# A change to a kernel

A Trainium2 kernel in raw Bass. Each change is traced through the code before it is run; then its result is given, and at the end why.

## The inputs

From the reference program:

~~~python
kernel_name = 'mk_conv_seq_d2_conv_nchw512_8b27bb'
~~~

The reference program's inputs, by name, type and shape:

~~~text
x: float32 [1, 512, 64, 64]
L0_conv_gn_w: float32 [512]
L0_conv_gn_b: float32 [512]
L0_conv_wq: float32 [512, 512]
L0_conv_bq: float32 [512]
L0_conv_wk: float32 [512, 512]
L0_conv_bk: float32 [512]
L0_conv_wv: float32 [512, 512]
L0_conv_bv: float32 [512]
L0_conv_wo: float32 [512, 512]
L0_conv_bo: float32 [512]
L1_conv_w_qkv: float32 [1536, 512]
L1_conv_w_dw: float32 [1536, 1, 5, 5]
L1_conv_w_pw: float32 [192, 8, 8]
L1_conv_w_proj: float32 [512, 1024]
L1_conv_bn_gamma: float32 [512]
L1_conv_bn_beta: float32 [512]
~~~

## The kernel

This version passes the check below. Parts that the changes do not touch are left out, as marked.

~~~python
from contextlib import ExitStack
import concourse.bass as bass
from concourse import mybir
F32 = mybir.dt.float32
F32R = mybir.dt.float32r
ALU = mybir.AluOpType
ACT = mybir.ActivationFunctionType
AX = mybir.AxisListType
P = 128
C = 512
IMG = 64
N = IMG * IMG
KC = C // P
BANK = 512
CHUNKS = N // BANK
GN_GROUP = 16
GN_EPS = 1e-6
HEADS = 16
HD = C // HEADS
SCALE = float(HD) ** -0.5
CREDIT = 8
def done(n):
    return n + CREDIT
class Scratch:
    def __init__(self, nc):
        self.qh = nc.dram_tensor("scratch_qh", (C, N), F32, kind="Internal").ap()
        self.ql = nc.dram_tensor("scratch_ql", (C, N), F32, kind="Internal").ap()
        self.kh = nc.dram_tensor("scratch_kh", (C, N), F32, kind="Internal").ap()
        self.kl = nc.dram_tensor("scratch_kl", (C, N), F32, kind="Internal").ap()
        self.num = nc.dram_tensor("scratch_num", (2, GROUPS, P, N), F32, kind="Internal").ap()
# ... lines 31 to 37 stand in the diff
            return ctx.enter_context(nc.sbuf_tensor(name, shape, dt))
        def sem(name):
            return ctx.enter_context(nc.semaphore(name))
        xs = sb("a_x", [P, KC, N])
        w = {r: sb(f"a_w{r}", [P, KC, C]) for r in "qkv"}
        par = sb("a_par", [P, KC, 4])
# ... lines 44 to 58 left out
        ps = [ctx.enter_context(nc.psum_tensor(f"a_ps{i}", [P, BANK], F32)) for i in range(8)]
# ... lines 60 to 79 left out
        def _(sp):
# ... lines 81 to 87 left out
            with sp.Fori(0, CHUNKS // 2) as i:
                for b in range(2):
                    n = i * 2 + b
                    for r, (hi_d, lo_d) in enumerate(((scr.qh, scr.ql), (scr.kh, scr.kl))):
# ... lines 92 to 99 left out
        def _(dve):
# ... lines 101 to 117 left out
            def affine(norm):
# ... lines 119 to 123 left out
                dve.tensor_tensor(spread[:], dev[:], mv[:, :, 1], ALU.add).then_inc(spread_ready, 1)
                dve.wait_ge(gsum, 2 * norm + 2)
                dve.tensor_scalar(var[:], ps[1][:, 0:KC], GN_EPS, None, ALU.add).then_inc(var_ready, 1)
# ... lines 127 to 130 left out
                link(dve.tensor_scalar(tmp[:], tmp[:], -0.5, 1.5, ALU.mult, ALU.add))
# ... lines 132 to 137 left out
            link(dve.tensor_tensor(mv[:, :, 0], tmp[:], aff[:, 0, 1, :], ALU.add))
# ... lines 139 to 142 left out
            for at in (slice(0, BANK), slice(BANK, N)):
                for k in range(KC):
                    dve.tensor_scalar(xs[:, k, at], xs[:, k, at], aff[:, 0, 0, k:k + 1],
                                      aff[:, 0, 1, k:k + 1], ALU.mult, ALU.add).then_inc(qn_ready, 1)
            with dve.Fori(0, CHUNKS // 2) as i:
                for b in range(2):
                    n = i * 2 + b
                    for m in range(8):
# ... lines 151 to 156 left out
                        dve.scalar_tensor_tensor(low[:, r, t, :], ps[g % 8][:], bias,
                                                 high[:, r, t, :].bitcast(F32), ALU.add,
                                                 ALU.subtract).then_inc(low_done, 1)
                    for t in range(4):
                        g = b * TILES + 8 + t
                        dve.wait_ge(mm_done, done(n * TILES + 8 + t + 1))
                        dve.tensor_tensor(v_tok[:, n * 4 + t, :], ps[g % 8][:], bv_rows[:],
                                          ALU.add).then_inc(v_done, 1)
        @block.scalar
        def _(act):
# ... lines 167 to 173 left out
            def normalise(n, b):
                for k in range(KC):
                    last = act.activation(vn[:, b, k, :], xs[:, k, bass.ds(n * BANK, BANK)], ACT.Identity,
                                          bias=aff[:, 1, 1, k:k + 1], scale=aff[:, 1, 0, k:k + 1])
                last.then_inc(vn_ready, 1)
            def pair(i, final):
# ... lines 180 to 195 left out
            with act.Fori(0, CHUNKS // 2 - 1) as i:
                pair(i, False)
            pair(CHUNKS // 2 - 1, True)
        @block.tensor
        def _(pe):
# ... lines 201 to 210 left out
            with pe.Fori(0, CHUNKS // 2) as i:
                for b in range(2):
                    n = i * 2 + b
                    for m in range(TILES):
# ... lines 215 to 223 left out
                        elif m >= 8:
                            pe.wait_ge(low_done, done(n * 8 + m - 8 + 1))
                        r, t = m // 4, m % 4
                        for k in range(KC):
                            if r == 0:
                                lhs, rhs = w["q"][:, k, t * P:(t + 1) * P], xs[:, k, bass.ds(n * BANK, BANK)]
                            elif r == 1:
# ... lines 231 to 235 left out
def stage_attention(nc, x, scr, v_tok, x1, x_in, ident_d):
    UNIT = 1024
    UNITS = N // UNIT
    KT = N // P
    PAIRS = KT // 2
    HS = 2 * KT
    OCT = 8
    OCTS = KT // OCT
    ADDS = 5
    SUMS = 3 * HD
# ... lines 246 to 252 stand in the diff
    TURNS = HEADS // HEADS_PER_TURN
    ALL = HEADS * UNITS
    PBUF = 2 * OCT
# ... lines 256 to 261 stand in the diff
            return ctx.enter_context(nc.sbuf_tensor(name, shape, dt))
        def pb(name, shape):
            return ctx.enter_context(nc.psum_tensor(name, shape, F32))
        def sem(name):
            return ctx.enter_context(nc.semaphore(name))
        kst = sb("b_kst", [P, 2, N], F32R)
        qst = sb("b_qst", [P, QBUF, UNIT], F32R)
# ... lines 269 to 271 left out
        ones = sb("b_ones", [P, 1])
        mx = sb("b_mx", [P, 2, QT, CHUNKS])
        mtop = sb("b_mtop", [P, QT])
        mhigh = sb("b_mhigh", [QT, P], F32R)
        mlow = sb("b_mlow", [QT, P], F32R)
        outn = sb("b_outn", [P, BANK])
# ... lines 278 to 286 stand in the diff
        v_in = sem("b_v_in")
        shift_in = sem("b_shift_in")
        scored = sem("b_scored")
        exped = sem("b_exped")
        times_v_done = sem("b_times_v_done")
        dve_added = sem("b_dve_added")
        pool_added = sem("b_pool_added")
        den_done = sem("b_den_done")
        max_mm = sem("b_max_mm")
        max_read = sem("b_max_read")
        top_ready = sem("b_top_ready")
        turned = sem("b_turned")
        shift_high = sem("b_shift_high")
        shift_low = sem("b_shift_low")
        out_read = sem("b_out_read")
        den_read = sem("b_den_read")
        out_stored = sem("b_out_stored")
        den_stored = sem("b_den_stored")
        counted = (*k_in, *q_in, v_in, shift_in, scored, exped, times_v_done, dve_added, pool_added,
                   den_done, max_mm, max_read, top_ready, turned, shift_high, shift_low, out_read, den_read, out_stored,
                   den_stored)
        heads = {n: a.rearrange("(h d) n -> h d n", d=HD) for n, a in
                 (("qh", scr.qh), ("ql", scr.ql), ("kh", scr.kh), ("kl", scr.kl))}
# ... lines 310 to 331 stand in the diff
            return isinstance(u, int) and u == n
        def back(bank, n, period):
            return next(d for d in range(1, period) if bank((n - d) % period) == bank(n))
        def units(i):
            for par in range(HEADS_PER_TURN):
                for c in range(UNITS):
                    head = i * HEADS_PER_TURN + par
                    yield head * UNITS + c, head, par, c
        @block.sync
        def _(sp):
            for s in counted:
                sp.sem_inc(s, MAX_CREDIT if s in (max_mm, max_read) else CREDIT)
            sp.dma_start(ident[:], ident_d).then_inc(consts, 16)
            def load_k(head, par):
                for row, name in ((0, "kh"), (HD, "kl"), (2 * HD, "kh")):
                    sp.dma_start(kst[row:row + HD, par, :].bitcast(F32), heads[name][head]).then_inc(k_in[par], 16)
            def load_q(head, c, b):
                for row, name in ((0, "qh"), (HD, "qh"), (2 * HD, "ql")):
                    sp.dma_start(qst[row:row + HD, b, :].bitcast(F32),
                                 heads[name][head, :, c * UNIT:(c + 1) * UNIT]).then_inc(q_in[b], 16)
            def load_shift(u, b):
                sp.wait_ge(shift_low, done(u + 1))
                for half, row in ((0, mhigh), (1, mlow)):
                    sp.dma_start(qst[SUMS + half:SUMS + half + 1, b, :].bitcast(F32).rearrange(
                        "o (t j) -> o t j", j=P),
                        row[:].bitcast(F32)).then_inc(shift_in, 16)
            def store(u, head, c):
                sp.wait_ge(out_read, done(u + 1))
                for half in (1, 0):
# ... lines 361 to 370 stand in the diff
                at = slice(part * UNIT, (part + 1) * UNIT)
                sp.dma_start(x1[:, :, at], x.rearrange("(k p) n -> p k n", p=P)[:, :, at]).then_inc(x_in, 16)
            load_k(0, 0)
            load_q(0, 0, 0)
            load_q(0, 1, 1)
            load_k(1, 1)
            load_q(0, 2, 2)
            load_shift(0, 0)
            def turn(i, first, final):
# ... lines 380 to 386 stand in the diff
                    if c == 0 and not (first and par == 0) and not (final and par == 1):
# ... lines 388 to 402 stand in the diff
                p = prob[:, b * OCT:(b + 1) * OCT, :]
                a_, b_ = sums[:, b, 0, :], sums[:, b, 1, :]
                pool.wait_ge(den_done, done(g - 1))
                pool.wait_ge(exped, done((g * OCT + 2) * 2))
                pool.tensor_tensor(a_, p[:, 0, :], p[:, 1, :], ALU.add).then_inc(pool_added, 1)
                for n, (acc, step) in enumerate(((a_, 2), (a_, 3), (b_, 6), (b_, 7))):
                    pool.wait_ge(pool_added, done(g * ADDS + n + 1))
                    pool.wait_ge(exped, done((g * OCT + step + 1) * 2))
                    if n == 2:
                        pool.wait_ge(dve_added, done(g + 1))
                    pool.tensor_tensor(acc, acc, p[:, step, :], ALU.add).then_inc(pool_added, 1)
            with pool.Fori(0, ALL * OCTS // 2) as j:
                for b in range(2):
                    eight_steps(j * 2 + b, b)
        def max_part(pair):
            n = (pair + EARLY) % PAIRS * PER_PAIR
# ... lines 419 to 436 stand in the diff
                pe.matmul(pscore[score_bank(hs)][:], kst[0:FULL, par, kt * P:(kt + 1) * P],
                          qst[0:FULL, b, at], start=True, stop=True).then_inc(scored, 1)
            def times_v(u, head, par, c, pair):
                if pair == 0:
                    pe.wait_ge(out_read, done(u))
                    if c == 0:
                        pe.wait_ge(v_in, done(head + 1))
                pe.wait_ge(exped, done(u * HS + (2 * pair + 2) * 2))
                for half in range(2):
                    for odd in range(2):
                        kt = 2 * pair + odd
                        row = (half * 2 + odd) * HD
                        mm = pe.matmul(pout[row:row + HD, :], vst[:, par, kt, :],
# ... lines 450 to 475 stand in the diff
                    behind = not (first and place == 0)
                    pe.wait_ge(shift_in, done((u + 1) * 32))
                    for pair in range(PAIRS):
                        ahead, products = max_part(pair)
                        target = place + ahead
                        if final and target >= TURN:
                            products = ()
                        t_par, t_buf = target // UNITS % 2, target % QBUF
                        if pair == PAIRS - EARLY and products:
# ... lines 485 to 494 stand in the diff
                                    times_v(u, head, par, c, old)
                                elif behind:
# ... lines 497 to 532 stand in the diff
            def unit(u, head, par, c, behind, values, shift):
                for kt in range(KT):
                    if kt % 2 == 0:
                        act.wait_ge(times_v_done, done(u * PAIRS + kt // 2 - PBUF // 2 + 1))
                    if kt % OCT == 0:
                        act.wait_ge(pool_added, done((u * OCTS + kt // OCT - 1) * ADDS))
                    for half in range(2):
                        hs = 2 * kt + half
                        act.wait_ge(scored, done(u * HS + hs + 1))
                        act.activation(prob[:, kt % PBUF, half * BANK:(half + 1) * BANK],
                                       pscore[score_bank(hs)][:], ACT.Exp,
# ... lines 544 to 600 stand in the diff
                    for pair in range(PAIRS):
                        ahead, products = max_part(pair)
                        if final and place + ahead >= TURN:
                            products = ()
                        shift = not (final and place == TURN - 1)
                        if pair == PAIRS - EARLY and shift:
                            top(u + 1, (place + 1) % 2)
                        for n in range(PER_PAIR):
                            if n == PER_PAIR - 1 and pair % (OCT // 2) == OCT // 2 - 1:
# ... lines 610 to 618 stand in the diff
def stage_output(nc, x1, x_in, chan_o, woT, ident_d, scr):
    R2 = 0.5 ** 0.5
    RING = 3
    WIDE = N // 2
    with ExitStack() as ctx:
        def sb(name, shape, dt=F32):
            return ctx.enter_context(nc.sbuf_tensor(name, shape, dt))
        def pb(name):
            return ctx.enter_context(nc.psum_tensor(name, [P, BANK], F32))
# ... lines 628 to 630 left out
        w_hi = sb("c_w_hi", [P, KC, C], F32R)
        w_lo = sb("c_w_lo", [P, KC, C], F32R)
        bo = sb("c_bo", [P, KC])
        bor = sb("c_bor", [P, KC])
        ident = sb("c_ident", [P, P])
        att = sb("c_att", [P, RING, KC, BANK])
# ... lines 637 to 643 stand in the diff
        sel = sb("c_sel", [P, CHUNKS, HEADS, HD], F32R)
        pinv = [pb(f"c_pinv{k}") for k in range(KC)]
        pout = [pb(f"c_pout{t}") for t in range(KC)]
        den_in = sem("c_den_in")
        ident_in = sem("c_ident_in")
        w_in = sem("c_w_in")
        att_in = [sem(f"c_att_in{r}") for r in range(RING)]
        chain = sem("c_chain")
# ... lines 652 to 658 left out
        att_high = sem("c_att_high")
        att_low = sem("c_att_low")
        bor_ready = sem("c_bor_ready")
        scaled = sem("c_scaled")
        mm_done = sem("c_mm_done")
        added = sem("c_added")
# ... lines 665 to 672 stand in the diff
                if n >= RING:
                    sp.wait_ge(att_low, n - RING + 1)
                for s, dst in ((0, att), (1, odd)):
                    sp.dma_start(dst[:, r, :, :], scr.att[s].rearrange("(k h) d n -> (h d) k n", k=KC)[
                        :, :, at]).then_inc(att_in[r], 16)
# ... lines 678 to 681 left out
        def _(pe):
# ... lines 683 to 693 left out
            for n in range(CHUNKS):
                if n + 1 < CHUNKS:
                    lay_out(n + 1)
                for t in range(KC):
# ... lines 698 to 707 left out
                    for k in range(KC):
                        mm = pe.matmul(pout[t][:], w_hi[:, k, t * P:(t + 1) * P], att_lo[:, n % 2, k, :],
                                       start=False, stop=(k == KC - 1))
                    mm.then_inc(mm_done, 1)
        @block.scalar
        def _(act):
            act.wait_ge(ident_in, 16)
            rows = ident[:].rearrange("p (h n) -> p n h", n=CHUNKS)
            for n in range(CHUNKS):
                act.activation(sel[:, n, :, :], rows[:, n, :].unsqueeze(2).to_broadcast([P, HEADS, HD]),
                               ACT.Copy).then_inc(selected, 1)
            act.wait_ge(w_in, 32)
            act.activation(w_hi[:], w[:], ACT.Copy).then_inc(w_high, 1)
# ... lines 721 to 723 left out
            def scale(half):
                for k in range(KC):
                    at = x1[:, k, half * WIDE:(half + 1) * WIDE]
                    act.activation(at, at, ACT.Identity, bias=bor[:, k:k + 1], scale=R2).then_inc(scaled, 1)
            scale(0)
            for n in range(CHUNKS):
# ... lines 730 to 732 left out
                act.activation(att_hi[:, n % 2, :, :], att[:, n % RING, :, :], ACT.Copy).then_inc(att_high, 1)
                if n == 1:
                    scale(1)
        @block.vector
        def _(dve):
            def quotients(n):
                r = n % RING
                dve.wait_ge(att_in[r], (n // RING + 1) * 32)
                dve.tensor_tensor(att[:, r, :, :], att[:, r, :, :], odd[:, r, :, :], ALU.add).then_inc(joined, 1)
                dve.wait_ge(joined, n + 1)
                for k in range(KC):
                    dve.wait_ge(spread, n * KC + k + 1)
                    dve.tensor_tensor(att[:, r, k, :], att[:, r, k, :], pinv[k][:], ALU.mult).then_inc(divided, 1)
            def low(n):
                dve.wait_ge(att_high, n + 1)
                if n >= 2:
# ... lines 749 to 761 stand in the diff
            dve.tensor_tensor(w_lo[:], w[:], w_hi[:].bitcast(F32), ALU.subtract).then_inc(w_split, 1)
            low(0)
            for n in range(CHUNKS):
                if n + 1 < CHUNKS:
                    quotients(n + 1)
                if n * BANK % WIDE == 0:
                    dve.wait_ge(scaled, (n * BANK // WIDE + 1) * KC)
                for t in range(KC):
# ... lines 770 to 773 left out
                    dve.scalar_tensor_tensor(at, pout[t][:], R2, at, ALU.mult, ALU.add).then_inc(added, 1)
GH = 8
ROLES = 3
GROUPS = C // P
# ... lines 778 to 780 left out
HPG = P // GH
EPS_ATT = 1e-15
def stage_linear(nc, w_all, dw_all, pw_all, mask_d, heads_d, ident_d, scr, x1):
# ... lines 784 to 787 left out
    SUB = BANK // P
    K, V, Q = range(ROLES)
    LAG = {K: 1, V: 1, Q: 3}
    RING = 4
    OUT_RING = 4
    BLK = P // 4
# ... lines 794 to 806 left out
    number, before, latest = {}, {}, {}
    for s in range(STEPS):
        for kind in "xc":
            for i in posts_at[s][kind]:
                parts = (("num", 0), ("den", 1)) if role_of(i) == Q else (("tr", 1 if kind == "x" else 0),)
                for what, bank in parts:
                    n = len(number)
                    number[kind, i, what] = n
                    before[n] = latest.get(bank)
                    latest[bank] = n
    final = {(kind, i): number[kind, i, "den" if role_of(i) == Q else "tr"] for kind, i in PIECES}
    v_order = [p for s in range(STEPS) for p in times_at[s]]
    v_number = {p: n for n, p in enumerate(v_order)}
    q_order = sorted((p for p in PIECES if role_of(p[1]) == Q), key=lambda p: number[(*p, "den")])
    q_number = {p: n for n, p in enumerate(q_order)}
# ... lines 822 to 825 left out
    with ExitStack() as ctx:
        def sb(name, shape, dt=F32):
            return ctx.enter_context(nc.sbuf_tensor(name, shape, dt))
        def pb(name):
            return ctx.enter_context(nc.psum_tensor(name, [P, BANK], F32))
# ... lines 831 to 840 left out
        piece = {kind: sb(f"d_piece_{kind}", [P, RING, BANK]) for kind in "cx"}
# ... lines 842 to 847 left out
        den = sb("d_den", [HPG, OUT_RING, BANK])
# ... lines 849 to 851 left out
        ident = sb("d_ident", [P, P])
        pmain, pvk = pb("d_pmain"), pb("d_pvk")
        pdw = [pb(f"d_pdw{i}") for i in range(4)]
        ppost = [pb(f"d_ppost{i}") for i in range(2)]
        consts = sem("d_consts")
# ... lines 857 to 874 left out
        def _(sp):
            for dst, src in ((mask, mask_d), (hmask, heads_d), (ident, ident_d)):
                sp.dma_start(dst[:], src).then_inc(consts, 16)
            for r in range(4):
                at = slice(r * BLK, (r + 1) * BLK)
                sp.dma_start(maskq[at, :], mask_d[at, at]).then_inc(consts, 16)
# ... lines 881 to 889 left out
            def store(kind, i):
                q, n, at = q_number[kind, i], chunk_of(kind, i), part_of(kind)
                r = q % OUT_RING
                sp.wait_ge(post_read, number[kind, i, "den"] + 1)
                sp.dma_start(scr.num[at, group_of(i), :, n * BANK:(n + 1) * BANK],
                             num[:, r, :]).then_inc(stored[r], 16)
                sp.dma_start(scr.den[at, group_of(i), :, n * BANK:(n + 1) * BANK],
                             den[:, r, :]).then_inc(stored[r], 16)
            load(0)
            load(1)
            for s in range(STEPS):
# ... lines 901 to 903 left out
                for kind in "xc":
                    for i in posts_at[s][kind]:
                        if role_of(i) == Q:
                            store(kind, i)
# ... lines 908 to 910 left out
        def _(pool):
            pool.wait_ge(consts, 16 * 7)
# ... lines 913 to 924 left out
            def blocks(g, kind):
                at = part_of(kind)
                pool.wait_ge(vk_read, g * 2 + at + 1)
                if g:
                    i = ((g - 1) * ROLES + Q) * CHUNKS + CHUNKS - 1
                    pool.wait_ge(post_done, number[kind, i, "den"] + 1)
# ... lines 931 to 943 left out
        def _(pe):
            pe.wait_ge(consts, 16 * 7)
            pe.wait_ge(zeroed, 6)
            def conv1(i):
# ... lines 948 to 953 left out
                for k in range(KC):
                    mm = pe.matmul(pmain[:], w[:, b, k, :], x1[:, k, n * BANK:(n + 1) * BANK],
                                   start=(k == 0), stop=(k == KC - 1))
                mm.then_inc(c_done, 1)
            def conv5(T):
# ... lines 959 to 963 left out
                for tap in range(TAPN):
                    dy, dx = tap // TAPS, tap % TAPS
                    for r in range(4):
                        rows = slice(r * BLK, (r + 1) * BLK)
                        for c in range(SUPER):
                            y = (ALONE + c) * ROWS + dy
                            mm = pe.matmul(pdw[r][c * BLK:(c + 1) * BLK, :].rearrange("p (r c) -> p r c", c=IMG),
                                           wtap[rows, b, tap, :], ypad[rows, b, y:y + ROWS, dx:dx + IMG],
                                           start=(tap == 0), stop=(tap == TAPN - 1))
                mm.then_inc(burst_done, 1)
# ... lines 974 to 983 left out
            def post(kind, i):
                pe.wait_ge(c_read if kind == "c" else x_read, i + 1)
                mine = piece[kind][:, i % RING, :]
# ... lines 987 to 999 left out
            def times_k(kind, i):
# ... lines 1001 to 1003 left out
                first, end = i % CHUNKS == 0, i % CHUNKS == CHUNKS - 1
                if first and v:
                    pe.wait_ge(vk_read, group_of(i) * 2 + at)
                for s in range(SUB):
                    mm = pe.matmul(pvk[:, 0:P + 1], tk[:, (at * CHUNKS + n) * SUB + s, :], tv[kind][:, i % 2, s, :],
                                   start=(first and s == 0), stop=(end and s == SUB - 1))
                mm.then_inc(vk_done, 1)
# ... lines 1011 to 1025 left out
        def _(act):
# ... lines 1027 to 1029 left out
            def slot(kind, i):
                if i >= RING:
                    act.wait_ge(post_done, final[kind, i - RING] + 1)
                return piece[kind][:, i % RING, :]
            def read_conv1(i):
# ... lines 1035 to 1041 left out
                act.activation(slot("c", i), pmain[:], func(i)).then_inc(c_read, 1)
# ... lines 1043 to 1049 left out
            def read_mix(i):
                T, n = i // CHUNKS, chunk_of("x", i)
                act.wait_ge(l_done, T * ALONE + n + 1)
                act.activation(slot("x", i), pdw[n][:], func(i)).then_inc(x_read, 1)
            def read_post(kind, i):
                n, at, group = chunk_of(kind, i), part_of(kind), group_of(i)
                role = role_of(i)
                if role == Q:
# ... lines 1058 to 1061 left out
                    act.activation(num[:, r, :], ppost[0][:], ACT.Copy).then_inc(post_read, 1)
                    act.wait_ge(post_done, number[kind, i, "den"] + 1)
                    act.activation(den[:, r, :], ppost[1][0:HPG, :], ACT.Copy, bias=EPS_ATT).then_inc(post_read, 1)
# ... lines 1065 to 1067 left out
                if role == K:
# ... lines 1069 to 1071 left out
                    first = (at * CHUNKS + n) * SUB
                    act.activation(tk[:, first:first + SUB, :], src, ACT.Copy).then_inc(post_read, 1)
                else:
# ... lines 1075 to 1079 left out
                    act.activation(tv[kind][:, i % 2, :, 0:P], src, ACT.Copy).then_inc(post_read, 1)
            def read_vk(kind, i):
# ... lines 1082 to 1085 left out
                act.activation(vks[:], pvk[:, 0:P + 1], ACT.Copy).then_inc(vk_read, 1)
# ... lines 1087 to 1102 left out
        def _(dve):
# ... lines 1104 to 1107 left out
            for T in range(TILES):
# ... lines 1109 to 1114 left out
                for tap in range(TAPN):
                    dy, dx = tap // TAPS, tap % TAPS
                    src = ypad[:, b, dy:dy + ALONE * ROWS, dx:dx + IMG]
                    if tap == 0:
                        add = dve.tensor_scalar(acc, src, dw[:, b, tap:tap + 1], None, ALU.mult)
                    else:
                        dve.wait_ge(dlink, T * TAPN + tap)
                        add = dve.scalar_tensor_tensor(acc, src, dw[:, b, tap:tap + 1], acc, ALU.mult, ALU.add)
                    add.then_inc(dlink, 1)
def stage_project(nc, wprojT, chan_bn, scr, x1, out):
# ... lines 1125 to 1127 left out
    with ExitStack() as ctx:
        def sb(name, shape, dt=F32):
            return ctx.enter_context(nc.sbuf_tensor(name, shape, dt))
# ... lines 1131 to 1133 left out
        par = sb("f_par", [P, KC, 2])
# ... lines 1135 to 1137 left out
        dens = proj[:, 0:2, :]
# ... lines 1139 to 1145 left out
        ps = [ctx.enter_context(nc.psum_tensor(f"f_ps{i}", [P, BANK], F32)) for i in range(8)]
        den_in = [sem(f"f_den_in{i}") for i in range(2)]
# ... lines 1148 to 1165 left out
        def _(sp):
            for s in (*num_in, *rden_in, divided, mm_done, copied, measured):
                sp.sem_inc(s, CREDIT)
            def store_inverse(n, b):
                at = bass.ds(n * BANK, BANK)
                sp.wait_ge(inverted, n + 1)
                sp.dma_start(scr.rden[:, at], dens[:, 1, at]).then_inc(inv_out[b], 16)
            for s, at in zip(den_in, (slice(0, BANK), slice(BANK, N))):
                sp.dma_start(dens[:, 0, at], scr.den.rearrange("a g h n -> (a g h) n")[:, at]).then_inc(s, 16)
            sp.dma_start(w[:], wprojT.rearrange("(m p) o -> p m o", p=P)).then_inc(w_in, 16)
            sp.dma_start(par[:], chan_bn).then_inc(w_in, 16)
            def turn(i, final):
                for b in range(2):
# ... lines 1179 to 1184 left out
                    for part in range(2):
                        sp.wait_ge(divided, done(n * 2 + part - 1))
                        for g in range(GROUPS):
                            row = (part * GROUPS + g) * HPG
                            sp.dma_start(rden[:, part, g, :], scr.rden[row:row + HPG, at].unsqueeze(1)
                                         .to_broadcast([HPG, GH, BANK])).then_inc(rden_in[part], 16)
# ... lines 1191 to 1204 left out
        def _(pe):
            pe.wait_ge(w_in, 32)
            with pe.Fori(0, CHUNKS // 2) as i:
                for b in range(2):
                    n = i * 2 + b
                    for t in range(KC):
# ... lines 1211 to 1213 left out
                        for m in range(MS):
                            mm = pe.matmul(ps[b * KC + t][:], w[:, m, t * P:(t + 1) * P], num[:, b, m, :],
                                           start=(m == 0), stop=(m == MS - 1))
                        mm.then_inc(mm_done, 1)
        @block.scalar
        def _(act):
            with act.Fori(0, CHUNKS // 2) as i:
                for b in range(2):
                    n = i * 2 + b
                    for t in range(KC):
                        act.wait_ge(mm_done, done(n * KC + t + 1))
                        act.activation(proj[:, t, bass.ds(n * BANK, BANK)], ps[b * KC + t][:],
                                       ACT.Copy).then_inc(copied, 1)
# ... lines 1227 to 1229 left out
            for t in range(KC):
                for h in range(2):
                    at = proj[:, t, h * HALF:(h + 1) * HALF]
                    act.activation(at, at, ACT.Identity, bias=coef[:, 1, t:t + 1],
                                   scale=coef[:, 0, t:t + 1]).then_inc(scaled, 1)
        @block.vector
        def _(dve):
# ... lines 1237 to 1242 left out
            def invert(n):
                at = slice(n * BANK, (n + 1) * BANK)
                if n < 2:
                    dve.wait_ge(den_in[n], 16)
                dve.reciprocal(dens[:, 1, at], dens[:, 0, at]).then_inc(inverted, 1)
            def divide(n, b):
                for part in range(2):
                    if part == 0:
                        dve.wait_ge(num_in[b], done(16 * (n // 2 + 1)))
                    dve.wait_ge(rden_in[part], done(64 * (n + 1)))
                    at = num[:, b, part * GROUPS:(part + 1) * GROUPS, :]
                    dve.tensor_tensor(at, at, rden[:, part, :, :], ALU.mult).then_inc(divided, 1)
# ... lines 1255 to 1272 left out
            dve.tensor_scalar(var[:], mv[:, :, 1], BN_EPS, None, ALU.add).then_inc(var_ready, 1)
# ... lines 1274 to 1282 left out
            for t in range(KC):
                for h in range(2):
                    dve.wait_ge(scaled, t * 2 + h + 1)
                    at = slice(h * HALF, (h + 1) * HALF)
                    dve.tensor_tensor(proj[:, t, at], proj[:, t, at], x1[:, t, at], ALU.add).then_inc(summed, 1)
def conv_seq(nc, x, chan, wqT, wkT, wvT, bv, bo, woT, w_all, dw_all, pw_all, wprojT, chan_bn,
             group_mean, mask, hmask, ident, out):
    scr = Scratch(nc)
    with nc.sbuf_tensor("v_tok", [P, N // P, C], F32) as v_tok, nc.semaphore("x_in") as x_in:
# ... lines 1292 to 1297 left out
def kernel(**inputs):
# ... lines 1299 to 1330 left out
    for name, v in arrays.items():
        v = np.ascontiguousarray(v)
        ins[f"in_{name}"] = v
        args.append(nc.dram_tensor(f"in_{name}", v.shape, mybir.dt.from_np(v.dtype), kind="ExternalInput").ap())
# ... lines 1335 to 1338 left out
~~~

## The check

Each version is built for the chip and then run in the instruction-level simulator with its race detector on. The run must end, and the outputs must be finite and agree with the reference within bounds. A version can fail by a data race, a semaphore race, a deadlock, NaN or inf, wrong values, a read of memory that it has not written, or a refusal by the build. The simulator fills memory that was never written with NaN and refuses most reads of bytes that still belong to an earlier tile. The race detector takes semaphore waits and drains, with what follows from them, as order. Queue order serves between TensorE's matmuls and transposes, except in the row-tile case below; on another engine it does not order a compute instruction's write after an earlier compute instruction's read, whatever the distance. It also counts as data races, when nothing orders them, two engines on one PSUM bank and 32-partition quadrant, reads included; two matmuls from different row tiles of one tiling mode into one bank and quadrant; and two Pool instructions in which different Q7 cores both read or both write the same 16 partitions, the cores being counted from each operand's start partition. A wait on an engine's compute instruction covers its earlier compute instructions. Most reads of SBUF or PSUM bytes last written under another tensor's name are refused, padding included.

## Change 1, to the kernel above

~~~diff
--- before.py
+++ after.py
@@ -31,7 +31,7 @@
         self.den = nc.dram_tensor("scratch_den", (2, GROUPS, HPG, N), F32, kind="Internal").ap()
         self.rden = nc.dram_tensor("scratch_rden", (2 * GROUPS * HPG, N), F32, kind="Internal").ap()
         self.att = nc.dram_tensor("scratch_att", (2, HEADS, HD, N), F32, kind="Internal").ap()
-        self.att_den = nc.dram_tensor("scratch_att_den", (HEADS, 2, N), F32, kind="Internal").ap()
+        self.att_den = nc.dram_tensor("scratch_att_den", (HEADS, 4, 2, N), F32, kind="Internal").ap()
 def stage_qkv(nc, x, chan, wqT, wkT, wvT, bv, group_mean, scr, v_tok):
     with ExitStack() as ctx:
         def sb(name, shape, dt=F32):
@@ -246,7 +246,7 @@
     FULL = SUMS + 2
     QT = UNIT // P
     MAXES = QT * CHUNKS
-    SLOTS = MAXES + 1
+    RING = 4
     MAX_CREDIT = 16 * MAXES
     HEADS_PER_TURN = 2
     TURN = HEADS_PER_TURN * UNITS
@@ -256,6 +256,7 @@
     QBUF = 4
     EARLY = 2
     PER_PAIR = MAXES // PAIRS
+    AHEAD = MAXES + EARLY * PER_PAIR
     T_AT = PER_PAIR
     with ExitStack() as ctx:
         def sb(name, shape, dt=F32):
@@ -278,9 +279,8 @@
         outd = sb("b_outd", [P, BANK])
         ident = sb("b_ident", [P, P])
         pscore = [pb(f"b_pscore{i}", [P, BANK]) for i in range(3)]
-        pmax = [pb(f"b_pmax{i}", [P, BANK]) for i in range(3)]
+        pmax = [pb(f"b_pmax{i}", [P, BANK]) for i in range(RING)]
         pout = pb("b_pout", [P, BANK])
-        pden = pb("b_pden", [P, BANK])
         consts = sem("b_consts")
         k_in = [sem(f"b_k_in{i}") for i in range(2)]
         q_in = [sem(f"b_q_in{i}") for i in range(QBUF)]
@@ -310,22 +310,50 @@
         block = ctx.enter_context(nc.Block())
         def score_bank(hs):
             return 1 if hs == HS - 1 else hs % 3
-        def max_bank(slot):
-            return slot % 3
-        def place_of(u, m):
-            return m if m < T_AT and not is_unit(u, 0) else m + 1
-        def bank_free(eng, u, m):
-            here = place_of(u, m)
-            there = here - back(max_bank, here, SLOTS)
-            if is_unit(u, 0):
-                if m >= 3:
-                    eng.wait_ge(max_read, maxima(m - 2))
-            elif there == T_AT:
-                eng.wait_ge(shift_low, done(u))
-            elif there < 0:
-                eng.wait_ge(max_read, maxima(u * MAXES + there + 1))
+        USES = []
+        for pair in range(PAIRS):
+            USES += [("max", PER_PAIR * pair + n, pair) for n in range(PER_PAIR - 1)]
+            if pair % (OCT // 2) == OCT // 2 - 1:
+                USES.append(("den", pair // (OCT // 2), pair))
+            USES.append(("max", PER_PAIR * pair + PER_PAIR - 1, pair))
+            if pair == PAIRS - EARLY:
+                USES.append(("turn", 0, pair))
+        PLACE = {use[:2]: j for j, use in enumerate(USES)}
+        assert len(USES) % RING == 1 and UNITS == RING
+        START = [("max", m) for m in range(MAXES + T_AT)] + [("turn", 0)]
+        START += [("max", m) for m in range(MAXES + T_AT, AHEAD)]
+        def bank_of(c, kind, n):
+            return (c + PLACE[kind, n]) % RING
+        def start_bank(j):
+            return (j - len(START)) % RING
+        def await_read(eng, u, kind, n):
+            if kind == "max":
+                eng.wait_ge(max_read, maxima(AHEAD + u * MAXES + n + 1))
+            elif kind == "den":
+                eng.wait_ge(den_read, done(u * OCTS + n))
             else:
-                eng.wait_ge(max_read, maxima(u * MAXES + (there if there < T_AT else there - 1) + 1))
+                eng.wait_ge(shift_low, done(u + 2))
+        def await_start(eng, j):
+            kind, n = START[j]
+            if kind == "max":
+                eng.wait_ge(max_read, maxima(n + 1))
+            else:
+                eng.wait_ge(shift_low, done(1))
+        def bank_free(eng, u, kind, n):
+            j = PLACE[kind, n] - RING
+            while True:
+                if j < 0:
+                    if is_unit(u, 0):
+                        return await_start(eng, j + len(START))
+                    u, j = u - 1, j + len(USES)
+                kind, n, pair = USES[j]
+                absent = (kind == "den" and n == 0 and is_unit(u, 0)
+                          or is_unit(u, ALL)
+                          or kind == "max" and (is_unit(u, ALL - 1) or is_unit(u, ALL - 2) and pair >= PAIRS - EARLY)
+                          or kind == "turn" and is_unit(u, ALL - 1))
+                if not absent:
+                    return await_read(eng, u, kind, n)
+                j -= RING
         def maxima(n):
             return n + MAX_CREDIT
         def is_unit(u, n):
@@ -361,10 +389,11 @@
                     at = c * UNIT + half * BANK
                     sp.dma_start(scr.att[:, head, :, at:at + BANK],
                                  outn[half * 2 * HD:(half + 1) * 2 * HD, :]).then_inc(out_stored, 16)
-                sp.wait_ge(den_read, done(u + 1))
+            def store_den(u, head, c, o):
+                sp.wait_ge(den_read, done(u * OCTS + o + 1))
                 for half in (1, 0):
                     at = c * UNIT + half * BANK
-                    sp.dma_start(scr.att_den[head, :, at:at + BANK],
+                    sp.dma_start(scr.att_den[head, o, :, at:at + BANK],
                                  outd[half * 2 * HD:(half + 1) * 2 * HD:HD, :]).then_inc(den_stored, 16)
             def load_x(part):
                 sp.wait_ge(v_in, done(HEADS))
@@ -380,7 +409,9 @@
                 for u, head, par, c in units(i):
                     place = par * UNITS + c
                     if not (first and place == 0):
-                        store(u - 1, head if c else head - 1, (c - 1) % UNITS)
+                        old = (u - 1, head if c else head - 1, (c - 1) % UNITS)
+                        store_den(*old, OCTS - 2)
+                        store(*old)
                     sp.wait_ge(scored, done(u * HS))
                     if not (final and place + 3 >= TURN):
                         load_q(i * HEADS_PER_TURN + (place + 3) // UNITS, (place + 3) % UNITS, (place + 3) % QBUF)
@@ -388,15 +419,21 @@
                         load_k(head + 1, 1 - par)
                     if final and 2 <= place < 6:
                         load_x(place - 2)
+                    if not (first and place == 0):
+                        store_den(*old, OCTS - 1)
+                    for o in range(OCTS - 2):
+                        store_den(u, head, c, o)
                     if not (final and place == TURN - 1):
                         load_shift(u + 1, (place + 1) % QBUF)
             turn(0, True, False)
             with sp.Fori(1, TURNS - 1) as i:
                 turn(i, False, False)
             turn(TURNS - 1, False, True)
+            store_den(ALL - 1, HEADS - 1, UNITS - 1, OCTS - 2)
             store(ALL - 1, HEADS - 1, UNITS - 1)
+            store_den(ALL - 1, HEADS - 1, UNITS - 1, OCTS - 1)
             sp.wait_ge(out_stored, done(ALL * 32))
-            sp.wait_ge(den_stored, done(ALL * 32))
+            sp.wait_ge(den_stored, done(ALL * OCTS * 32))
         @block.gpsimd
         def _(pool):
             def eight_steps(g, b):
@@ -419,18 +456,15 @@
             return (1 if pair < PAIRS - EARLY else 2), range(n, n + PER_PAIR)
         @block.tensor
         def _(pe):
-            pe.wait_ge(consts, 16 + 4)
-            def max_product(u, m, par, b):
+            pe.wait_ge(consts, 16 + 3)
+            def max_product(bank, m, par, b):
                 t, j = m // CHUNKS, m % CHUNKS
-                bank_free(pe, u, m)
-                pe.matmul(pmax[max_bank(place_of(u, m))][:], qst[0:SUMS, b, t * P:(t + 1) * P],
+                pe.matmul(pmax[bank][:], qst[0:SUMS, b, t * P:(t + 1) * P],
                           kst[0:SUMS, par, j * BANK:(j + 1) * BANK], start=True,
                           stop=True).then_inc(max_mm, 1)
-            def transpose_shift(u):
+            def transpose_shift(bank, u):
                 pe.wait_ge(top_ready, done(u + 1))
-                if not is_unit(u, ALL - 1):
-                    pe.wait_ge(max_read, maxima((u + 1) * MAXES + T_AT - 3 + 1))
-                pe.transpose(pmax[max_bank(T_AT)][0:QT, 0:P], mtop[:], ident[:]).then_inc(turned, 1)
+                pe.transpose(pmax[bank][0:QT, 0:P], mtop[:], ident[:]).then_inc(turned, 1)
             def scores(u, hs, par, b):
                 kt, at = hs // 2, slice(hs % 2 * BANK, (hs % 2 + 1) * BANK)
                 pe.wait_ge(exped, done(u * HS + hs - back(score_bank, hs, HS) + 1))
@@ -450,26 +484,26 @@
                                        prob[:, kt % PBUF, half * BANK:(half + 1) * BANK],
                                        start=(pair == 0), stop=(pair == PAIRS - 1))
                 mm.then_inc(times_v_done, 1)
-            def denominators(u, o):
-                if o == 0:
-                    pe.wait_ge(den_read, done(u))
+            def denominators(bank, u, o):
                 pe.wait_ge(pool_added, done((u * OCTS + o + 1) * ADDS))
                 for half in range(2):
                     for s in range(2):
                         row = (half * 2 + s) * HD
-                        mm = pe.matmul(pden[row:row + 1, :], ones[:],
+                        mm = pe.matmul(pmax[bank][row:row + 1, :], ones[:],
                                        sums[:, o % 2, s, half * BANK:(half + 1) * BANK],
-                                       start=(o == 0), stop=(o == OCTS - 1))
+                                       start=True, stop=True)
                 mm.then_inc(den_done, 1)
             pe.wait_ge(q_in[0], done(48))
             pe.wait_ge(k_in[0], done(48))
-            for m in range(MAXES):
-                max_product(0, m, 0, 0)
-            pe.wait_ge(q_in[1], done(48))
-            for m in range(EARLY * PER_PAIR):
-                if m == T_AT:
-                    transpose_shift(0)
-                max_product(1, m, 0, 1)
+            for j, (kind, n) in enumerate(START):
+                if j == MAXES:
+                    pe.wait_ge(q_in[1], done(48))
+                if j >= RING:
+                    await_start(pe, j - RING)
+                if kind == "turn":
+                    transpose_shift(start_bank(j), 0)
+                else:
+                    max_product(start_bank(j), n % MAXES, 0, n // MAXES)
             def turn(i, first, final):
                 for u, head, par, c in units(i):
                     place = par * UNITS + c
@@ -485,10 +519,14 @@
                             pe.wait_ge(q_in[t_buf], done((i * (TURN // QBUF) + target // QBUF + 1) * 48))
                             if target % UNITS == 0:
                                 pe.wait_ge(k_in[t_par], done((i + target // TURN + 1) * 48))
+                        def one_maximum(n):
+                            if products:
+                                bank_free(pe, u, "max", PER_PAIR * pair + n)
+                                max_product(bank_of(c, "max", PER_PAIR * pair + n), products[n], t_par, t_buf)
                         for part in range(4):
                             scores(u, 4 * pair + part, par, place % QBUF)
-                            for m in products[part:part + 1] if part < 3 else ():
-                                max_product(u + ahead, m, t_par, t_buf)
+                            if part < 3:
+                                one_maximum(part)
                         if pair % 2:
                             for old in (pair - 3, pair - 2):
                                 if old >= 0:
@@ -497,36 +535,35 @@
                                     times_v(u - 1, head, par if c else 1 - par, (c - 1) % UNITS, PAIRS + old)
                         if pair % (OCT // 2) == OCT // 2 - 1:
                             o = pair // (OCT // 2)
-                            if o:
-                                denominators(u, o - 1)
-                            elif behind:
-                                denominators(u - 1, OCTS - 1)
-                        for m in products[3:]:
-                            max_product(u + ahead, m, t_par, t_buf)
+                            if o or behind:
+                                bank_free(pe, u, "den", o)
+                                denominators(bank_of(c, "den", o), u if o else u - 1, (o - 1) % OCTS)
+                        one_maximum(3)
                         if pair == PAIRS - EARLY and not (final and place == TURN - 1):
-                            transpose_shift(u + 1)
+                            bank_free(pe, u, "turn", 0)
+                            transpose_shift(bank_of(c, "turn", 0), u + 1)
             turn(0, True, False)
             with pe.Fori(1, TURNS - 1) as i:
                 turn(i, False, False)
             turn(TURNS - 1, False, True)
             for pair in (PAIRS - 2, PAIRS - 1):
                 times_v(ALL - 1, HEADS - 1, 1, UNITS - 1, pair)
-            denominators(ALL - 1, OCTS - 1)
+            bank_free(pe, ALL, "den", 0)
+            denominators(bank_of(0, "den", 0), ALL - 1, OCTS - 1)
         @block.scalar
         def _(act):
             def read_out(u):
                 act.wait_ge(times_v_done, done((u + 1) * PAIRS))
                 act.wait_ge(out_stored, done(u * 32))
                 act.activation(outn[:], pout[:], ACT.Copy).then_inc(out_read, 1)
-            def read_den(u):
-                act.wait_ge(den_done, done((u + 1) * OCTS))
-                act.wait_ge(den_stored, done(u * 32))
-                act.activation(outd[:], pden[:], ACT.Copy).then_inc(den_read, 1)
-            def high_shift(u):
+            def read_den(bank, u, o):
+                act.wait_ge(den_done, done(u * OCTS + o + 1))
+                act.wait_ge(den_stored, done((u * OCTS + o) * 32))
+                act.activation(outd[:], pmax[bank][:], ACT.Copy).then_inc(den_read, 1)
+            def high_shift(bank, u):
                 act.wait_ge(turned, done(u + 1))
                 act.wait_ge(shift_in, done(u * 32))
-                act.activation(mhigh[:], pmax[max_bank(T_AT)][0:QT, 0:P], ACT.Copy,
-                               scale=-1.0).then_inc(shift_high, 1)
+                act.activation(mhigh[:], pmax[bank][0:QT, 0:P], ACT.Copy, scale=-1.0).then_inc(shift_high, 1)
             def copy_v(head, par):
                 act.activation(vst[:, par, :, :], v_tok[:, :, bass.ds(head * HD, HD)],
                                ACT.Copy).then_inc(v_in, 1)
@@ -544,57 +581,60 @@
                                        scale=SCALE).then_inc(exped, 1)
                     if behind and kt == 4:
                         read_out(u - 1)
-                    if behind and kt == OCT + 2:
-                        read_den(u - 1)
+                    if kt % OCT == 0:
+                        g = kt // OCT - 2
+                        if g >= 0 or behind:
+                            where = bank_of(c, "den", g + 1) if kt else bank_of((c - 1) % UNITS, "den", OCTS - 1)
+                            read_den(where, u if g >= 0 else u - 1, g % OCTS)
                     if values and kt == OCT + 4:
                         act.wait_ge(times_v_done, done(head * UNITS * PAIRS))
                         copy_v(head + 1, 1 - par)
                     if shift and kt == 2 * (PAIRS - EARLY) + 1:
-                        high_shift(u + 1)
+                        high_shift(bank_of(c, "turn", 0), u + 1)
             def turn(i, first, final):
                 for u, head, par, c in units(i):
                     place = par * UNITS + c
                     unit(u, head, par, c, not (first and place == 0),
                          c == 1 and not (final and par == HEADS_PER_TURN - 1), not (final and place == TURN - 1))
             copy_v(0, 0)
-            high_shift(0)
+            high_shift(start_bank(MAXES + T_AT), 0)
             turn(0, True, False)
             with act.Fori(1, TURNS - 1) as i:
                 turn(i, False, False)
             turn(TURNS - 1, False, True)
+            read_den(bank_of(UNITS - 1, "den", OCTS - 1), ALL - 1, OCTS - 2)
             read_out(ALL - 1)
-            read_den(ALL - 1)
+            read_den(bank_of(0, "den", 0), ALL - 1, OCTS - 1)
         @block.vector
         def _(dve):
-            def read_max(u, m, b):
+            def read_max(bank, u, m, b):
                 t, j = m // CHUNKS, m % CHUNKS
                 dve.wait_ge(max_mm, maxima(u * MAXES + m + 1))
-                dve.tensor_reduce(mx[:, b, t, j:j + 1], pmax[max_bank(place_of(u, m))][:], AX.X, ALU.max).then_inc(max_read, 1)
+                dve.tensor_reduce(mx[:, b, t, j:j + 1], pmax[bank][:], AX.X, ALU.max).then_inc(max_read, 1)
             def top(u, b):
                 dve.wait_ge(max_read, maxima((u + 1) * MAXES))
                 dve.wait_ge(turned, done(u))
                 dve.tensor_reduce(mtop[:], mx[:, b], AX.X, ALU.max).then_inc(top_ready, 1)
-            def low_shift(u):
+            def low_shift(bank, u):
                 dve.wait_ge(shift_high, done(u + 1))
                 dve.wait_ge(shift_in, done(u * 32))
-                dve.scalar_tensor_tensor(mlow[:], pmax[max_bank(T_AT)][0:QT, 0:P], -1.0, mhigh[:].bitcast(F32),
+                dve.scalar_tensor_tensor(mlow[:], pmax[bank][0:QT, 0:P], -1.0, mhigh[:].bitcast(F32),
                                          ALU.mult, ALU.subtract).then_inc(shift_low, 1)
             def add(g, b):
                 dve.wait_ge(den_done, done(g - 1))
                 dve.wait_ge(exped, done((g * OCT + 6) * 2))
                 dve.tensor_tensor(sums[:, b, 1, :], prob[:, b * OCT + 4, :], prob[:, b * OCT + 5, :],
                                   ALU.add).then_inc(dve_added, 1)
-            dve.memset(pden[:], 0.0).then_inc(consts, 1)
             dve.memset(ones[:], 1.0).then_inc(consts, 1)
             for par in range(2):
                 dve.memset(kst[SUMS:P, par, :].bitcast(F32), 1.0).then_inc(consts, 1)
-            for m in range(MAXES):
-                read_max(0, m, 0)
-            top(0, 0)
-            for m in range(EARLY * PER_PAIR):
-                read_max(1, m, 1)
-                if m == T_AT:
-                    low_shift(0)
+            for j, (kind, n) in enumerate(START):
+                if j == MAXES:
+                    top(0, 0)
+                if kind == "max":
+                    read_max(start_bank(j), n // MAXES, n % MAXES, n // MAXES)
+                if j == MAXES + T_AT + 1:
+                    low_shift(start_bank(MAXES + T_AT), 0)
             def turn(i, final):
                 for u, head, par, c in units(i):
                     place = par * UNITS + c
@@ -610,9 +650,9 @@
                                 o = pair // (OCT // 2)
                                 add(u * OCTS + o, o % 2)
                             if products:
-                                read_max(u + ahead, products[n], (place + ahead) % 2)
+                                read_max(bank_of(c, "max", PER_PAIR * pair + n), u + ahead, products[n], (place + ahead) % 2)
                             if n == 0 and pair == PAIRS - EARLY + 1 and shift:
-                                low_shift(u + 1)
+                                low_shift(bank_of(c, "turn", 0), u + 1)
             with dve.Fori(0, TURNS - 1) as i:
                 turn(i, False)
             turn(TURNS - 1, True)
@@ -637,7 +677,7 @@
         odd = sb("c_odd", [P, RING, KC, BANK])
         att_hi = sb("c_att_hi", [P, 2, KC, BANK], F32R)
         att_lo = sb("c_att_lo", [P, 2, KC, BANK], F32R)
-        dens = sb("c_dens", [P, 2, BANK])
+        dens = sb("c_dens", [P, 8, BANK])
         inv = sb("c_inv", [P, BANK])
         inv_hi = sb("c_inv_hi", [P, BANK], F32R)
         inv_lo = sb("c_inv_lo", [P, BANK], F32R)
@@ -665,8 +705,9 @@
         block = ctx.enter_context(nc.Block())
         @block.sync
         def _(sp):
-            for s in range(2):
-                sp.dma_start(dens[:, s, :], scr.att_den[:, s, :].rearrange("h (a n) -> h a n", n=BANK)).then_inc(den_in, 16)
+            for s in range(8):
+                sp.dma_start(dens[:, s, :], scr.att_den[:, s // 2, s % 2, :].rearrange(
+                    "h (a n) -> h a n", n=BANK)).then_inc(den_in, 16)
             sp.dma_start(ident[:], ident_d).then_inc(ident_in, 16)
             for n in range(CHUNKS):
                 r, at = n % RING, slice(n * BANK, (n + 1) * BANK)
@@ -749,13 +790,15 @@
                     dve.wait_ge(mm_done, (n - 1) * KC)
                 dve.tensor_tensor(att_lo[:, n % 2, :, :], att[:, n % RING, :, :], att_hi[:, n % 2, :, :].bitcast(F32),
                                   ALU.subtract).then_inc(att_low, 1)
-            dve.wait_ge(den_in, 32)
-            dve.tensor_tensor(dens[:, 0, :], dens[:, 0, :], dens[:, 1, :], ALU.add).then_inc(chain, 1)
-            dve.wait_ge(chain, 1)
+            dve.wait_ge(den_in, 16 * 8)
+            for step, half in enumerate((4, 2, 1)):
+                dve.tensor_tensor(dens[:, 0:half, :], dens[:, 0:half, :], dens[:, half:2 * half, :],
+                                  ALU.add).then_inc(chain, 1)
+                dve.wait_ge(chain, step + 1)
             dve.reciprocal(inv[:], dens[:, 0, :]).then_inc(chain, 1)
-            dve.wait_ge(chain, 2)
+            dve.wait_ge(chain, 4)
             dve.tensor_copy(inv_hi[:], inv[:]).then_inc(chain, 1)
-            dve.wait_ge(chain, 3)
+            dve.wait_ge(chain, 5)
             dve.tensor_tensor(inv_lo[:], inv[:], inv_hi[:].bitcast(F32), ALU.subtract).then_inc(inv_ready, 1)
             quotients(0)
             dve.wait_ge(w_high, 1)
~~~

### Trace

1. Hunks in order.
- `att_den` becomes (HEADS, 4, 2, N).
- `SLOTS` goes. `RING = 4` and `AHEAD` arrive.
- `pmax` grows from 3 to 4 banks and `pden` goes.
- `USES`, `PLACE`, `START`, `bank_of` and `bank_free` replace the old slot rule.
- SP gets `store_den` per octet, and the `den_stored` end count is multiplied by OCTS.
- PE waits consts 16 + 3. Each `denominators` call is a closed group in a `pmax` bank.
- ACT `read_den` runs once per octet. `high_shift` takes a bank.
- DVE drops the `pden` memset. `read_max` and `low_shift` take banks.
- Output stage: `c_dens` goes from 2 to 8 slices, with eight loads and a three-step tree. `chain` waits move to 4 and 5.

2. Constants: QT = 8, MAXES = 64, PAIRS = 16, PER_PAIR = 4, OCTS = 4, AHEAD = 72, ALL = 64. `USES` holds 64 maxima, 4 dens and 1 turn, which is 69, and 69 % 4 = 1. With c = u % 4, `(c + PLACE) % RING` is the global index u*69 + j modulo 4. `START` has 68 + 1 + 4 = 73 entries, and `(j - 73) % 4` continues the same numbering backwards. The ring is consistent.

3. Does each wait name the right read? A maximum in unit u at n is product (u+1)*64 + 8 + n for pair < 14, and (u+2)*64 + n - 56 after; both are 72 + 64u + n, matching `maxima(AHEAD + u * MAXES + n + 1)`. Den n in unit u is octet u*4 + n - 1, so count u*4 + n is right. The turn in unit u handles shift u+1, so `shift_low` at u + 2 is right, and `low_shift` itself waits on `shift_high`, so ACT's read is covered too.

4. Absent uses. Unit 0 lacks den 0. Final places 6 (ahead 2) and 7 lack maxima, and unit 63 lacks the turn; the `absent` test names exactly these. Den 0 of unit 63 (place 15) walks 11, 7, 3, then unit 62 places 68, 64, 60 (absent) and 56, which is pair 13, present. Den 3 (67) walks past the absent turn at 63 to den 0 at 15. The closing call for unit 64 walks to place 32 of unit 63, den 1, and awaits den_read 253. Inside the Fori, `is_unit` is false, but u there covers 8 to 55, whose predecessors lack nothing. The walk loses no live use.

5. Start. PE at j = 68 awaits entry 64, transposes into bank (68 - 73) % 4 = 3, and at j = 72 awaits `shift_low`. DVE runs `top(0, 0)` before entry 64, skips 68, reads 69, then runs `low_shift`. PE issues 69 without the shift. There is no cycle.

6. Do ACT, PE and DVE name one bank? `read_den` at kt = 0 uses den 3 of the previous c with octet (u-1, 2); kt = 8 uses den 0 with (u-1, 3); kt = 16 and 24 use dens 1 and 2. PE writes `(o - 1) % OCTS` of u, or of u-1 for o = 0. These agree. The maxima use `PER_PAIR * pair + n` on both PE and DVE.

7. Could the new PE waits deadlock? Den 0 sits at place 15; its bank is next used at 19, pair 4 part 2. ACT reads it after exps hs 16 and 17, and PE has issued those scores at parts 0 and 1. Den 3 at place 67 is reused at place 2 of the next unit, pair 0 part 2, after hs 0 and 1 are issued. Places 32 and 49 behave the same way. Den 3 itself waits for the turn at 63: ACT's `high_shift` follows kt = 29, pair 14, already scored, and DVE's `low_shift` follows place 64, which PE issues before 67. PE never withholds what ACT or DVE needs.

8. SP against ACT with one `outd`. ACT order in unit u is den (u-1,2), out, den (u-1,3), den (u,0), den (u,1), shift. SP order is `store_den(*old, OCTS - 2)`, `store`, q and k loads, `store_den(*old, OCTS - 1)`, two more dens, `load_shift`. These match. Each ACT write waits `den_stored` for every prior octet, and the next store waits the new `den_read`, so no other increment can fill that count. `load_q` for place + 3 still precedes PE's need at pair 14 of unit u+1. The tail also matches: den 2, out, den 3.

9. `outd[:]` copies all 128 rows, while den writes rows 0, 32, 64 and 96 only; is anything unwritten now that the memset is gone? Every `pmax` bank receives full [P, 512] max products in START before any den, under the same name. The leftover rows are finite and are not stored (step HD). PSUM page: `start=True` clears only the bank and quadrant written, and the four matmuls lie in four quadrants, so closed groups do not hurt each other. PE's order and `den_done` on the last matmul cover the set.

10. Pool and DVE sums: `den_done` at g - 1 still guards slot g % 2, and den increments once per octet as before. `mx` slot reuse: a write for unit u+2 comes in unit u, behind a later `max_mm`, and PE's transpose had waited `top_ready` for unit u earlier. It is ordered.

11. consts: ident 16, ones 1 and two kst memsets give 16 + 3. PSUM: 3 + 4 + 1 = 8 banks.

12. Output-stage space in bytes per partition. w, w_hi, w_lo 24576; bo and bor 32; ident 512; att and odd 49152; att_hi and att_lo 32768; dens 16384; three inv 6144; sel 16384: 145952. The outer `v_tok` adds 65536, giving 211488 against about 208 KiB from the SBUF page. Line 628 to 630 is unseen; w is counted as [P, KC, C]. x1 is taken to share `v_tok`, since `load_x` waits for all of `v_in`. The margin is about 1,300 bytes: tight, but it fits.

13. Tree: eight loads give `den_in` 128. Halves 4, 2, 1 raise `chain` to 1, 2, 3, each waited; reciprocal makes 4, the copy 5, and the waits agree. Slices s//2, s%2 cover all octets and both rows, so the sum equals the old accumulation up to rounding. In-place out equals in0 element by element. The end wait ALL*OCTS*32 = 8192 matches 256 stores of two DMAs; the Trainium skill does not say what a semaphore's largest value is.

14. Weighing: no fault found. The riskiest new access is the den matmul into a bank shared with maxima and the turn; `bank_free(pe, u, "den", o)` closes it. What remains is the narrow SBUF margin with unseen lines. The forecast is a pass.

Verdict before the run: it passes the check (chance of passing: 86 in 100).

### Result

The version passed the check. It also gave the right result on a Trainium2 chip.

## Why change 1 passed

A near version deadlocked:

~~~text
DeadlockException: Deadlock detected!
simulate(): machine quiescent with 5 timeline(s) still parked — deadlock:
  The program has branches, so an instruction said to be still to come may never run.
  Core 0: PE is stuck at I-13403 (EventSemaphore, just before kernel.py:491): b_max_read (Sem138) is 5120 and must be >= 5204. Everything found on this core that adds to it has run; DVE I-23088 (TensorReduce, kernel.py:612) is the last in program order.
[cut]
~~~

From that version to this one:

~~~diff
--- before.py
+++ after.py
@@ -349,4 +349,5 @@
                 kind, n, pair = USES[j]
                 absent = (kind == "den" and n == 0 and is_unit(u, 0)
+                          or is_unit(u, ALL)
                           or kind == "max" and (is_unit(u, ALL - 1) or is_unit(u, ALL - 2) and pair >= PAIRS - EARLY)
                           or kind == "turn" and is_unit(u, ALL - 1))
~~~

The easiest place to break is the closing call `bank_free(pe, ALL, "den", 0)`. There is no unit 64, yet the walk starts inside it. Den 0 has place 15, so the first candidate is place 11, the maximum with n = 11.

The added clause `or is_unit(u, ALL)` rejects places 11, 7 and 3. The walk then enters unit 63, whose maxima are also absent. It goes from 68 in steps of four to 32, which is den 1, and waits for `den_read` at `done(253)`. ACT does that read, so the bank is free for the last octet.

The near version lacks that clause. Place 11 of unit 64 then counts as live, and `await_read` asks for `maxima(72 + 64 * 64 + 11 + 1)`. That is 4180 + 1024 = 5204, the value in the message. All maxima give 64 * 64 + 1024 = 5120, where `b_max_read` stood, so PE waits for a read that nobody issues. The message says that everything found that adds to the semaphore has run.

The deciding rule comes from the code and the message: a wait may name only a use that is issued. The passing run and the chip run agree with the rest of the ring arithmetic.

The trace in hindsight. The forecast was right. Step 4 decided it: its walk for unit 64, ending at "den 1, and awaits den_read 253", recounts correctly and is exactly what the near version got wrong. One sentence there is false: "the `absent` test names exactly these" follows a list of unit 0's den 0, the late maxima and unit 63's turn. The test has a further clause, `is_unit(u, ALL)`, for every use of unit 64; the later walk relies on it without naming it.

Step 12 rested on left-out lines: it counted `w` as [P, KC, C] and took `x1` to share `v_tok`. Its sum is right under those guesses, and the result settles that the stage fits. The run also settles step 13's doubt for a count of 8192 plus the credit.

To carry over. When PSUM banks become a ring shared by several kinds of use and each wait is derived by walking back to the previous use, run that walk for the call after the last unit as well. Compare the awaited count with the total that is ever incremented.
